# A change to a kernel

A Trainium2 kernel in raw Bass. Each change is traced through the code before it is run; then its result is given, and at the end why.

## The inputs

From the reference program:

~~~python
kernel_name = 'mk_gnn_resnorm_d1_gnn_r32_f15448'
_drawn_inputs = setup_inputs
def setup_inputs(seed: int=0):
    np.random.seed(seed)
    _w = jnp.asarray
    def _rec_inputs():
        import jax
        import jax.numpy as jnp
        _gk = jax.random.key(seed)
        x = -0.0001126 + 1 * jax.random.normal(jax.random.fold_in(_gk, 1), (3125, 256), jnp.float32)
        src = jax.random.randint(jax.random.fold_in(_gk, 2), (50000,), 0, 3125, jnp.int32)
        dst = jax.random.randint(jax.random.fold_in(_gk, 3), (50000,), 0, 3125, jnp.int32)
        _o = jnp.argsort(dst, stable=True)
        src = src[_o]
        dst = dst[_o]
        edge_type_8 = jax.random.randint(jax.random.fold_in(_gk, 12), (50000,), 0, 8, jnp.int32)
        return (x, src, dst, edge_type_8)
    x, src, dst, edge_type_8 = _rec_inputs()
    def _L0_gnn_setup():
        import jax, jax.numpy as jnp
        import numpy as np
        N, E, R, H, D = (30000, 9375, 8, 8, 32)
        IN_F = 256
        NEG_SLOPE = 0.2
        key = jax.random.key(seed)
        k = jax.random.split(key, 6)
        x = jax.random.normal(k[0], (N, IN_F), dtype=jnp.float32)
        W = jax.random.normal(k[1], (R, H * D, IN_F), dtype=jnp.float32) * 0.05
        attn_src = jax.random.normal(k[2], (H, D), dtype=jnp.float32) * 0.1
        attn_dst = jax.random.normal(k[3], (H, D), dtype=jnp.float32) * 0.1
        edge_index = jax.random.randint(k[4], (2, E), 0, N, dtype=jnp.int64) if jax.config.read('jax_enable_x64') else jax.random.randint(k[4], (2, E), 0, N, dtype=jnp.int32)
        edge_type = jax.random.randint(k[5], (E,), 0, R, dtype=edge_index.dtype)
        return dict(x=x, W=W, attn_src=attn_src, attn_dst=attn_dst, edge_index=edge_index, edge_type=edge_type)
    _L0_gnn_all = _L0_gnn_setup()
    _L0_gnn_in = {k: v for k, v in _L0_gnn_all.items() if k in ('W', 'attn_src', 'attn_dst')}
    del _L0_gnn_all
    return {'x': x, 'src': src, 'dst': dst, 'edge_type_8': edge_type_8, 'L0_gnn_W': _L0_gnn_in['W'], 'L0_gnn_attn_src': _L0_gnn_in['attn_src'], 'L0_gnn_attn_dst': _L0_gnn_in['attn_dst']}
def setup_inputs(seed=0):
    import zlib
    import numpy as np
    out = dict(_drawn_inputs(seed))
    spreads = {}
    factors = {}
    for name, (base, spread) in spreads.items():
        noise = np.random.default_rng([zlib.crc32(name.encode()), seed]).standard_normal(out[name].shape)
        drawn = base * np.exp(spread * noise) if base else spread * noise
        out[name] = jnp.asarray(drawn.astype(out[name].dtype))
    for name, factor in factors.items():
        out[name] = (out[name] * factor).astype(out[name].dtype)
    return out
~~~

## The kernel

This version passes the check below. Parts that the changes do not touch are left out, as marked.

~~~python
import numpy as np
N, F = 3125, 256
R, H, D = 8, 8, 32
E = 50000
NEG_SLOPE = 0.2
DENOM_EPS = 1e-12
LN_EPS = 1e-5
P = 128
KT = F // P
WINDOWS = -(-N // P)
TAIL = N - (WINDOWS - 1) * P
EP = 125
T = 4
GE = EP * T
GROUPS = E // GE
STEPS = GROUPS - 1 + WINDOWS
Q = 4
QUADS = STEPS // Q
SLOTS = 3
ROW = F + H
HD = D + 1
GROW = ROW + H
C = 4
PRE = 5
PAD = 32
BIG = 1e30
assert GROUPS * GE == E and QUADS * Q == STEPS and PRE * WINDOWS == STEPS + 1
assert (QUADS - 1) % SLOTS == 0 and WINDOWS % (2 * C) == 1
def gnn_kernel(nc, x, src, dst, etype, W, attn_src, attn_dst, out):
    import concourse.bass as bass
    from concourse import mybir
    from contextlib import ExitStack
    ALU = mybir.AluOpType
    ACT = mybir.ActivationFunctionType
    F32 = mybir.dt.float32
    F32R = mybir.dt.float32r
    I32 = mybir.dt.int32
    AXX = mybir.AxisListType.X
    ds = bass.ds
    with ExitStack() as ctx:
        def sb(name, shape, dt=F32, c=ctx):
            return c.enter_context(nc.sbuf_tensor(name, shape, dt))
        def ps(name):
            return ctx.enter_context(nc.psum_tensor(name, [P, 512], F32))
        def sem(name):
            return ctx.enter_context(nc.semaphore(name))
        def dram(name, shape, dt=F32):
            return nc.dram_tensor(name, shape, dt, kind="Internal").ap()
        table = dram("table", [N * R, ROW])
        rec_d = dram("rec_d", [GROUPS, EP, T * 4], I32)
        brk_d = dram("brk_d", [GROUPS, 2 * GE])
        dstrow_d = dram("dstrow_d", [GROUPS, GE])
        xT_d = dram("xT_d", [WINDOWS, P, 2 * KT * P])
        sdst_d = dram("sdst_d", [WINDOWS, P, 2 * H * R])
        ident = sb("ident", [P, P])
        iota_row = sb("iota_row", [P, P], I32)
        iota_col = sb("iota_col", [P, 1], I32)
        pcol = sb("pcol", [P, 1])
        cnt = sb("cnt", [P, STEPS])
        win = sb("win", [P, STEPS])
        win128 = sb("win128", [P, STEPS])
        node = sb("node", [P, STEPS])
        keep = sb("keep", [P, STEPS])
        gtab = sb("gtab", [1, STEPS], I32)
        wtab = sb("wtab", [1, STEPS], I32)
        rec = sb("rec", [EP, STEPS, T, 4], I32)
        sdS = sb("sdS", [EP, STEPS, T, H])
        eps = sb("eps", [P, 1])
        build = ExitStack()
        ones = sb("ones", [P, P], c=build)
        headsel = sb("headsel", [P, 2, H], c=build)
        attn_col = sb("attn_col", [P, 2, 2], c=build)
        Bd = sb("Bd", [P, 2, 2 * H], c=build)
        Wnat = sb("Wnat", [P, 2 * R, F], c=build)
        WT = [sb(f"WT{l}", [P, KT, R * F], F32R, build) for l in "hl"]
        A = [sb(f"A{l}", [P, KT, 2 * H * R], F32R, build) for l in "hl"]
        dstE = sb("dstE", [GROUPS, GE], I32, build)
        srcE = sb("srcE", [GROUPS, GE], I32, build)
        typE = sb("typE", [GROUPS, GE], I32, build)
        recE = sb("recE", [GROUPS, GE, 4], I32, build)
        neE = sb("neE", [GROUPS, GE], c=build)
        brkE = sb("brkE", [GROUPS, 2, GE], c=build)
        dstF = sb("dstF", [GROUPS, GE], c=build)
        wlast = sb("wlast", [GROUPS, 1], I32, build)
        glast = sb("glast", [GROUPS, 1], c=build)
        cmp = sb("cmp", [GROUPS, STEPS], c=build)
        xin = sb("xin", [P, 2, C, F], c=build)
        xTs = sb("xTs", [P, 2, C, 2, KT * P], F32R, build)
        sdo = sb("sdo", [P, 2, C, 2, H * R], F32R, build)
        ssrc = sb("ssrc", [P, WINDOWS, R * H], c=build)
        xT = sb("xT", [P, 2, 2, KT, P], F32R, build)
        hbuf = sb("hbuf", [P, 2, R, H, HD], c=build)
        drow = sb("drow", [P, PRE, GE], c=build)
        sdw = sb("sdw", [P, PRE, 2, H * R], F32R, build)
        ohT = sb("ohT", [P, 2, GE], F32R, build)
        rmask = sb("rmask", [EP, 2, T, R], c=build)
        sdm = sb("sdm", [EP, 2, T * H, R], c=build)
        build.close()
        G = sb("G", [EP, SLOTS, Q * T, GROW])
        idx = sb("idx", [EP, SLOTS, Q * T], I32)
        sraw = sb("sraw", [EP, T * Q, H])
        s4 = sb("s4", [EP, T, Q, PAD])
        sT = sb("sT", [P, GE])
        fwd = sb("fwd", [P, GE])
        mT = sb("mT", [P, GE])
        brk = sb("brk", [P, 2, 2, GE])
        dif = sb("dif", [EP, T * Q, H])
        onehot = sb("onehot", [EP, 2, T, P])
        M = sb("M", [P, 2, H])
        dab = sb("dab", [P, 2, 2 * H])
        eab = sb("eab", [P, 2, 2 * H])
        accS = sb("accS", [P, 2, ROW])
        tsum = sb("tsum", [P, 2, ROW])
        accW = sb("accW", [P, WINDOWS, H, HD])
        xres = sb("xres", [P, WINDOWS, F])
        rden = sb("rden", [P, PRE, H])
        st = sb("st", [P, PRE, 6])
        mv = sb("mv", [P, PRE, 2])
        rstd = sb("rstd", [P, PRE])
        psX = [ps(f"psX{b}") for b in range(2)]
        psH = [ps(f"psH{b}") for b in range(4)]
        psE = [ps(f"psE{b}") for b in range(2)]
        psT, psM = psX
        psP = psH
        edges_in, w_in, attn_in = sem("edges_in"), sem("w_in"), sem("attn_in")
        consts0, consts = sem("consts0"), sem("consts")
        prep, rec_out, tabs = sem("prep"), sem("rec_out"), sem("tabs")
        ne_made, last_made, cols_made = sem("ne_made"), sem("last_made"), sem("cols_made")
        cmp_made, win_made, keep_made, cnt_mm = sem("cmp_made"), sem("win_made"), sem("keep_made"), sem("cnt_mm")
        bd_made, a_mm, a_hi, a_lo = sem("bd_made"), sem("a_mm"), sem("a_hi"), sem("a_lo")
        wt_mm, wt_hi, wt_lo = sem("wt_mm"), sem("wt_hi"), sem("wt_lo")
        x_in = [sem(f"x_in{b}") for b in range(2)]
        xt_mm, xt_hi, xt_lo = sem("xt_mm"), sem("xt_hi"), sem("xt_lo")
        sc_mm, ssrc_out, sd_hi, sd_lo = sem("sc_mm"), sem("ssrc_out"), sem("sd_hi"), sem("sd_lo")
        chunk_st = [sem(f"chunk_st{b}") for b in range(2)]
        xT_in = [sem(f"xT_in{b}") for b in range(2)]
        h_mm, h_out, hs_out = sem("h_mm"), sem("h_out"), sem("hs_out")
        h_st = [sem(f"h_st{b}") for b in range(2)]
        drow_in = [sem(f"drow_in{b}") for b in range(PRE)]
        sdw_in = [sem(f"sdw_in{b}") for b in range(PRE)]
        rec_in = [sem(f"rec_in{b}") for b in range(PRE)]
        oht, rm_made, sd_mm, sdm_made, sd_done = sem("oht"), sem("rm_made"), sem("sd_mm"), sem("sdm_made"), sem("sd_done")
        idx_made = sem("idx_made")
        gath = [[sem(f"gath{z}_{g}") for g in range(Q)] for z in range(SLOTS)]
        zeroed, xres_in = sem("zeroed"), sem("xres_in")
        sraw_made, s4_made = sem("sraw_made"), sem("s4_made")
        sT_mm, sT_out = sem("sT_mm"), sem("sT_out")
        brk_in = [sem(f"brk_in{b}") for b in range(2)]
        fwd_made, mT_made, m_mm = sem("fwd_made"), sem("mT_made"), sem("m_mm")
        dif_made, w_made, first_made = sem("dif_made"), sem("w_made"), sem("first_made")
        oh_made, msg_made, p_mm = sem("oh_made"), sem("msg_made"), sem("p_mm")
        mnew, dab_made, eab_made = sem("mnew"), sem("dab_made"), sem("eab_made")
        acc_scaled = sem("acc_scaled")
        scaled, acc_made, acc_st = sem("scaled"), sem("acc_made"), sem("acc_st")
        rd_made, y_made, ysum_made, stats_made = sem("rd_made"), sem("y_made"), sem("ysum_made"), sem("stats_made")
        mv_made, root_made, rstd_made, o_made, o_st = sem("mv_made"), sem("root_made"), sem("rstd_made"), sem("o_made"), sem("o_st")
        block = ctx.enter_context(nc.Block())
        TABS = 5
        SWEEPS = (WINDOWS - 1) // 2
        CHUNKS = (WINDOWS - 1) // C
        @block.sync
        def _(sp):
            sp.dma_start(dstE[:, :], dst.rearrange("(g e) -> g e", g=GROUPS)).then_inc(edges_in, 16)
            for r in range(R):
                sp.dma_start(Wnat[:, 2 * r:2 * r + 2, :], W[r].rearrange("(a o) f -> o a f", a=2)).then_inc(w_in, 16)
            sp.dma_start(srcE[:, :], src.rearrange("(g e) -> g e", g=GROUPS)).then_inc(edges_in, 16)
            sp.dma_start(typE[:, :], etype.rearrange("(g e) -> g e", g=GROUPS)).then_inc(edges_in, 16)
            sp.wait_ge(prep, 7)
            sp.dma_start(rec_d.rearrange("g p c -> g (p c)"), recE[:, :, :].rearrange("g e c -> g (e c)")).then_inc(rec_out, 16)
            sp.dma_start(brk_d, brkE[:, :, :].rearrange("g a e -> g (a e)")).then_inc(rec_out, 16)
            sp.dma_start(dstrow_d, dstF[:, :]).then_inc(rec_out, 16)
            sp.wait_ge(rec_out, 48)
            sp.wait_ge(tabs, TABS)
            def stage(s, j, cond):
                g = sp.value_load(gtab[0:1, ds(s, 1)], min_val=0, max_val=GROUPS - 1)
                if cond is not None:
                    sp.wait_ge(oht, cond)
                sp.dma_start(drow[:, j, :], dstrow_d[ds(g, 1), :].to_broadcast([P, GE])).then_inc(drow_in[j], 16)
                sp.dma_start(rec[:, ds(s, 1), :, :].rearrange("p a t c -> p (a t c)"),
                             rec_d[ds(g, 1), :, :].rearrange("a p c -> p (a c)")).then_inc(rec_in[j], 16)
            for j in range(PRE):
                stage(j, j, None)
            with sp.Fori(1, WINDOWS - 1) as i:
                for j in range(PRE):
                    stage(i * PRE + j, j, i * PRE + j + 1 - PRE)
            for j in range(PRE - 1):
                s = (WINDOWS - 1) * PRE + j
                stage(s, j, s + 1 - PRE)
            def breaks(q, b):
                for g_ in range(Q):
                    g = sp.value_load(gtab[0:1, ds(q * Q + g_, 1)], min_val=0, max_val=GROUPS - 1)
                    sp.dma_start(brk[g_ * PAD:g_ * PAD + H, b, :, :].rearrange("p a e -> p (a e)"),
                                 brk_d[ds(g, 1), :].to_broadcast([H, 2 * GE])).then_inc(brk_in[b], 16)
            def keep_acc(s, b):
                w = sp.value_load(wtab[0:1, ds(s, 1)], min_val=0, max_val=WINDOWS - 1)
                sp.wait_ge(acc_made, s + 3)
                sp.wait_ge(acc_st, s * 16 + 32)
                sp.dma_start(accW[:, ds(w, 1), :, :].rearrange("p a h d -> p (a h d)"), accS[:, b, :]).then_inc(acc_st, 16)
            sp.wait_ge(zeroed, 3)
            sp.wait_ge(acc_made, 2)
            breaks(0, 0)
            breaks(1, 1)
            for b in range(2):
                sp.dma_start(accW[:, b, :, :].rearrange("p h d -> p (h d)"), accS[:, b, :]).then_inc(acc_st, 16)
                sp.wait_ge(acc_st, 16 * (b + 1))
            sp.dma_start(xres[:, 0:WINDOWS - 1, :], x[0:(WINDOWS - 1) * P, :].rearrange("(w p) f -> p w f", p=P)).then_inc(xres_in, 16)
            sp.dma_start(xres[0:TAIL, WINDOWS - 1, :], x[(WINDOWS - 1) * P:N, :]).then_inc(xres_in, 16)
            for g_ in range(Q):
                keep_acc(g_, g_ % 2)
            with sp.Fori(0, (QUADS - 3) // 2) as i:
                for b in range(2):
                    q = i * 2 + b + 2
                    sp.wait_ge(mT_made, q - 1)
                    breaks(q, b)
                    for g_ in range(Q):
                        keep_acc((q - 1) * Q + g_, g_ % 2)
            sp.wait_ge(mT_made, QUADS - 2)
            breaks(QUADS - 1, (QUADS - 1) % 2)
            for s in range((QUADS - 2) * Q, STEPS):
                keep_acc(s, s % 2)
            for c in range(WINDOWS // PRE):
                sp.wait_ge(o_made, PRE * (c + 1))
                whole = PRE if c + 1 < WINDOWS // PRE else PRE - 1
                sp.dma_start(out[c * PRE * P:(c * PRE + whole) * P, :].rearrange("(w p) f -> p w f", p=P),
                             xres[:, c * PRE:c * PRE + whole, :]).then_inc(o_st, 16)
            sp.dma_start(out[(WINDOWS - 1) * P:N, :], xres[0:TAIL, WINDOWS - 1, :]).then_inc(o_st, 16)
            sp.wait_ge(o_st, 16 * (WINDOWS // PRE + 1))
        @block.gpsimd
        def _(pool):
            nc.gpsimd.memset(ident[:, :], 0.0).then_inc(consts0, 1)
            nc.gpsimd.memset(headsel[:, :, :], 1.0).then_inc(consts0, 1)
            nc.gpsimd.iota(iota_row[:, :], pattern=[[1, P]], base=0, channel_multiplier=0).then_inc(consts, 1)
            nc.gpsimd.iota(iota_col[:, :], pattern=[[1, 1]], base=0, channel_multiplier=1).then_inc(consts, 1)
            nc.gpsimd.memset(ones[:, :], 1.0).then_inc(consts, 1)
            pool.wait_ge(consts0, 2)
            nc.gpsimd.affine_select(out=ident[:, :], in_=ident[:, :], compare_op=ALU.not_equal, fill=1.0,
                                    base=0, pattern=[[-1, P]], channel_multiplier=1).then_inc(consts, 1)
            nc.gpsimd.affine_select(out=headsel[:, :, :], in_=headsel[:, :, :], compare_op=ALU.is_ge, fill=0.0,
                                    base=0, pattern=[[P, 2], [-D, H]], channel_multiplier=1).then_inc(consts0, 1)
            pool.wait_ge(consts0, 3)
            nc.gpsimd.affine_select(out=headsel[:, :, :], in_=headsel[:, :, :], compare_op=ALU.is_ge, fill=0.0,
                                    base=D - 1, pattern=[[-P, 2], [D, H]], channel_multiplier=-1).then_inc(consts, 1)
            def stage_scores(s, j, cond):
                w = pool.value_load(wtab[0:1, ds(s, 1)], min_val=0, max_val=WINDOWS - 1)
                if cond is not None:
                    pool.wait_ge(sd_mm, cond)
                pool.dma_start(sdw[:, j, :, :].rearrange("p a c -> p (a c)").bitcast(F32),
                               sdst_d[ds(w, 1), :, :].rearrange("a p c -> p (a c)")).then_inc(sdw_in[j], 16)
            pool.wait_ge(tabs, TABS)
            for b, n in ((0, CHUNKS // 2 + 1), (1, CHUNKS // 2)):
                pool.wait_ge(chunk_st[b], 32 * n)
            for j in range(PRE):
                stage_scores(j, j, None)
            with pool.Fori(1, WINDOWS - 1) as i:
                for j in range(PRE):
                    stage_scores(i * PRE + j, j, i * PRE + j + 1 - PRE)
            for j in range(PRE - 1):
                s = (WINDOWS - 1) * PRE + j
                stage_scores(s, j, s + 1 - PRE)
            for j, n in ((0, WINDOWS), (1, WINDOWS), (2, WINDOWS), (3, WINDOWS), (4, WINDOWS - 1)):
                pool.wait_ge(rec_in[j], 16 * n)
            for b, n in ((0, SWEEPS + 1), (1, SWEEPS)):
                pool.wait_ge(h_st[b], 16 * n)
            pool.wait_ge(sd_done, STEPS)
            def gather(q, z, cond, n=None):
                if n is not None:
                    for g in range(Q):
                        pool.wait_ge(gath[z][g], n)
                nc.gpsimd.tensor_copy(idx[:, z, :].rearrange("p (g t) -> p g t", g=Q),
                                      rec[:, ds(q * Q, Q), :, 0]).then_inc(idx_made, 1)
                pool.wait_ge(idx_made, q + 1)
                pool.nop(nofuse=True)
                for g in range(Q):
                    if cond is not None:
                        pool.wait_ge(p_mm, cond + g)
                        pool.nop(nofuse=True)
                    for t in range(T):
                        nc.gpsimd.indirect_dma_start(G[:, z, g * T + t, 0:ROW], None, table,
                                                     bass.IndirectOffsetOnAxis(ap=idx[:, z, g * T + t:g * T + t + 1], axis=0)).then_inc(gath[z][g], 16)
            for z in range(SLOTS):
                gather(z, z, None)
            with pool.Fori(1, QUADS // SLOTS) as i:
                for z in range(SLOTS):
                    gather(i * SLOTS + z, z, (i * SLOTS + z - SLOTS) * Q + 1, i * 16 * T)
            gather(QUADS - 1, 0, (QUADS - 1 - SLOTS) * Q + 1, (QUADS // SLOTS) * 16 * T)
            pool.wait_ge(xres_in, 32)
            for c in range(WINDOWS // PRE):
                pool.wait_ge(y_made, c + 1)
                cs = slice(c * PRE, (c + 1) * PRE)
                nc.gpsimd.tensor_tensor(xres[:, cs, :].rearrange("p w (h d) -> p (w h) d", h=H), accW[:, cs, :, 0:D].rearrange("p w h d -> p (w h) d"),
                                        xres[:, cs, :].rearrange("p w (h d) -> p (w h) d", h=H), ALU.add).then_inc(ysum_made, 1)
        @block.tensor
        def _(pe):
            HI_LO = ((0, 0), (0, 1), (1, 0))
            pe.wait_ge(consts, 5)
            pe.wait_ge(cmp_made, 1)
            nc.tensor.matmul(psE[0][:, 0:STEPS], ones[0:GROUPS, :], cmp[:, :], start=True, stop=True).then_inc(cnt_mm, 1)
            pe.wait_ge(w_in, 16 * R)
            for c in range(2 * R):
                if c >= 2:
                    pe.wait_ge(wt_lo, c - 1)
                for k in range(KT):
                    mm = nc.tensor.transpose(psX[c % 2][:, k * P:(k + 1) * P], Wnat[:, c, k * P:(k + 1) * P], ident[:, :])
# ... lines 304 to 313 left out
            def turn_x(n, b, cb, j):
                if not (isinstance(n, int) and n < 2):
                    pe.wait_ge(sd_lo, n - 1)
                    pe.wait_ge(ssrc_out, n - 1)
                for k in range(KT):
                    mm = nc.tensor.transpose(psX[b][:, k * P:(k + 1) * P], xin[:, cb, j, k * P:(k + 1) * P], ident[:, :])
                mm.then_inc(xt_mm, 1)
            def score(n, b, cb, j):
                pe.wait_ge(xt_lo, n + 1)
                for k in range(KT):
                    for m, (xp, ap) in enumerate(HI_LO):
                        mm = nc.tensor.matmul(psX[b][:, 256:384], xTs[:, cb, j, xp, k * P:(k + 1) * P], A[ap][:, k, :],
                                              start=k + m == 0, stop=k == KT - 1 and m == 2)
                mm.then_inc(sc_mm, 1)
            def chunk(c, cb, landed, tiles=C):
                pe.wait_ge(x_in[cb], landed)
                for j in range(tiles):
                    turn_x(c * C + j, j % 2, cb, j)
                    if j:
                        score(c * C + j - 1, (j - 1) % 2, cb, j - 1)
                score(c * C + tiles - 1, (tiles - 1) % 2, cb, tiles - 1)
            chunk(0, 0, 16)
            chunk(1, 1, 16)
            with pe.Fori(1, CHUNKS // 2) as i:
                for cb in range(2):
                    chunk(i * 2 + cb, cb, i * 16 + 16)
            chunk(CHUNKS, 0, 16 * (CHUNKS // 2 + 1), 1)
            def sd_step(s, j, b, c, n):
                pe.wait_ge(sdw_in[j], n)
                pe.wait_ge(oht, s + 1)
                if c is not None:
                    pe.wait_ge(sdm_made, c)
                for t in range(T):
                    for m in range(2):
                        mm = nc.tensor.matmul(psE[b][0:EP, t * 64:t * 64 + 64],
                                              ohT[:, b, :].rearrange("p (e t) -> p t e", t=T)[:, t, :],
                                              sdw[:, j, m, :], start=m == 0, stop=m == 1)
                mm.then_inc(sd_mm, 1)
            def table_tile(i, b, landed, steps, hcond, first):
                pe.wait_ge(xT_in[b], landed)
                done = 0
                for c in range(4):
                    if hcond is not None:
                        pe.wait_ge(h_out, hcond + c)
                    for k in range(KT):
# ... lines 359 to 366 left out
            table_tile(1, 1, 16, PRE, 1, False)
            with pe.Fori(1, SWEEPS) as i:
                for b in range(2):
                    table_tile(i * 2 + b, b, i * 16 + 16, PRE, (i * 2 + b - 1) * 4 + 1, False)
            n = WINDOWS - 1
            table_tile(n, 0, 16 * (SWEEPS + 1), PRE - 1, (n - 1) * 4 + 1, False)
            def sums(q, g, z):
                s = q * Q + g
                pe.wait_ge(oh_made, s + 1)
                pe.wait_ge(msg_made, s + 1)
                pe.wait_ge(first_made, q + 1)
                if not (isinstance(q, int) and q == 0):
                    pe.wait_ge(scaled, s - 3)
                for t in range(T):
                    mm = nc.tensor.matmul(psP[g][:, 0:GROW], onehot[:, g % 2, t, :], G[:, z, g * T + t, :],
                                          start=t == 0, stop=t == T - 1)
                mm.then_inc(p_mm, 1)
            def turn_scores(q):
                pe.wait_ge(s4_made, q + 1)
                if not (isinstance(q, int) and q == 0):
                    pe.wait_ge(sT_out, q)
                for t in range(T):
                    mm = nc.tensor.transpose(psT[:, t * P:t * P + EP], s4[:, t, :, :].rearrange("p g h -> p (g h)"), ident[0:EP, 0:EP])
                mm.then_inc(sT_mm, 1)
            def turn_max(q):
                pe.wait_ge(mT_made, q + 1)
                if not (isinstance(q, int) and q == 0):
                    pe.wait_ge(first_made, q)
                for t in range(T):
                    mm = nc.tensor.transpose(psM[0:EP, t * P:(t + 1) * P], mT[:, :].rearrange("p (e t) -> p t e", t=T)[:, t, :], ident[:, :])
                mm.then_inc(m_mm, 1)
            def quad(q, z):
                sums(q - 1, 0, z)
                turn_scores(q)
                sums(q - 1, 1, z)
                turn_max(q)
                sums(q - 1, 2, z)
                sums(q - 1, 3, z)
# ... lines 405 to 407 left out
            for q in range(1, SLOTS + 1):
                quad(q, q - 1)
            with pe.Fori(1, (QUADS - 1) // SLOTS) as i:
                for z in range(SLOTS):
                    quad(i * SLOTS + z + 1, z)
            for g in range(Q):
                sums(QUADS - 1, g, (QUADS - 1) % SLOTS)
        @block.scalar
        def _(act):
            def load_chunk(c, cb):
                act.dma_start(xin[:, cb, :, :], x[ds(c * C * P, C * P), :].rearrange("(j p) f -> p j f", p=P)).then_inc(x_in[cb], 16)
            for a, v in enumerate((attn_src, attn_dst)):
                act.dma_start(attn_col[:, a, :], v.rearrange("h d -> (h d)").rearrange("(a o) -> o a", a=2), allow_slow_non_contiguous=True).then_inc(attn_in, 16)
# ... lines 421 to 430 left out
            def keep_xT(n, b, cb, j):
                act.wait_ge(xt_mm, n + 1)
                nc.scalar.copy(xTs[:, cb, j, 0, :], psX[b][:, 0:256]).then_inc(xt_hi, 1)
            def keep_scores(n, b, cb, j):
                act.wait_ge(sc_mm, n + 1)
                nc.scalar.copy(sdo[:, cb, j, 0, :], psX[b][:, 320:384]).then_inc(sd_hi, 1)
                nc.scalar.copy(ssrc[:, ds(n, 1), :].rearrange("p a c -> p (a c)"), psX[b][:, 256:320]).then_inc(ssrc_out, 1)
            def store_chunk(c, cb, tiles=C):
                if tiles == C:
                    act.wait_ge(xt_lo, c * C + C)
                    act.dma_start(xT_d[ds(c * C, C), :, :].rearrange("j p c -> p j c"),
                                  xTs[:, cb, :, :, :].rearrange("p j a c -> p j (a c)").bitcast(F32)).then_inc(chunk_st[cb], 16)
                    act.wait_ge(sd_lo, c * C + C)
                    act.dma_start(sdst_d[ds(c * C, C), :, :].rearrange("j p c -> p j c"),
                                  sdo[:, cb, :, :, :].rearrange("p j a c -> p j (a c)").bitcast(F32)).then_inc(chunk_st[cb], 16)
                else:
# ... lines 447 to 450 left out
            def keep_chunk(c, cb, stored, load, tiles=C):
                if stored is not None:
                    act.wait_ge(chunk_st[cb], stored)
                for j in range(tiles):
                    keep_xT(c * C + j, j % 2, cb, j)
                    if j:
                        keep_scores(c * C + j - 1, (j - 1) % 2, cb, j - 1)
                if load is not None:
                    load()
                keep_scores(c * C + tiles - 1, (tiles - 1) % 2, cb, tiles - 1)
                store_chunk(c, cb, tiles)
            keep_chunk(0, 0, None, lambda: load_chunk(2, 0))
            keep_chunk(1, 1, None, lambda: load_chunk(3, 1))
            with act.Fori(1, CHUNKS // 2 - 1) as i:
                for cb in range(2):
                    keep_chunk(i * 2 + cb, cb, i * 32, lambda: load_chunk(i * 2 + cb + 2, cb))
# ... lines 467 to 470 left out
            def load_xT(n, b):
                act.dma_start(xT[:, b, :, :, :].rearrange("p a k n -> p (a k n)").bitcast(F32), xT_d[ds(n, 1), :, :].rearrange("a p c -> p (a c)")).then_inc(xT_in[b], 16)
            def keep_tile(i, b, stored, load, rows=P):
                if stored is not None:
                    act.wait_ge(h_st[b], stored)
                nc.scalar.copy(hbuf[:, b, :, :, D], ssrc[:, ds(i, 1), :].rearrange("p a (r h) -> p (a r) h", r=R)).then_inc(hs_out, 1)
                for c in range(4):
                    act.wait_ge(h_mm, i * 4 + c + 1)
                    nc.scalar.copy(hbuf[:, b, 2 * c:2 * c + 2, :, 0:D].rearrange("p r h d -> p (r h) d"),
                                   psH[c][:, :].rearrange("p (r d) -> p r d", d=D)).then_inc(h_out, 1)
                if load is not None:
                    load_xT(i + 2, b)
                act.wait_ge(h_out, i * 4 + 4)
                act.wait_ge(hs_out, i + 1)
                act.dma_start(table[ds(i * P * R, rows * R), :].rearrange("(p r) c -> p (r c)", r=R),
                              hbuf[0:rows, b, :, :, :].rearrange("p r h d -> p (r h d)")).then_inc(h_st[b], 16)
            for b, n in ((0, CHUNKS // 2 + 1), (1, CHUNKS // 2)):
# ... lines 488 to 491 left out
            for b in range(2):
                keep_tile(b, b, None, True)
            with act.Fori(1, SWEEPS - 1) as i:
                for b in range(2):
                    keep_tile(i * 2 + b, b, i * 16, True)
# ... lines 497 to 500 left out
            for b, n in ((0, SWEEPS + 1), (1, SWEEPS)):
                act.wait_ge(h_st[b], 16 * n)
            act.wait_ge(sd_done, STEPS)
            def keep_sT(q):
                act.wait_ge(sT_mm, q + 1)
                if not (isinstance(q, int) and q == 0):
                    act.wait_ge(fwd_made, q)
                nc.scalar.activation(sT[:, :].rearrange("p (e t) -> p e t", t=T),
                                     psT[:, :].rearrange("p (t e) -> p e t", t=T)[:, 0:EP, :], ACT.Relu).then_inc(sT_out, 1)
            def weights(q, z):
                act.wait_ge(dif_made, q + 1)
                gw = G[:, z, :, 0:ROW].rearrange("p (g t) (h d) -> p g t h d", g=Q, h=H)
                for g in range(Q):
                    i_ = nc.scalar.activation(gw[:, g, :, :, D],
                                              dif[:, :, :].rearrange("p (t g) h -> p g t h", g=Q)[:, g, :, :], ACT.Exp)
                i_.then_inc(w_made, 1)
            def shifts(q, g):
                s = q * Q + g
                b = g % 2
                act.wait_ge(dab_made, s * 2 + 4)
                act.wait_ge(acc_made, s + 1)
                nc.scalar.activation(eab[:, b, :], dab[:, b, :], ACT.Exp).then_inc(eab_made, 1)
                act.wait_ge(eab_made, s + 1)
                for h in range(H):
                    i_ = nc.scalar.activation(tsum[:, b, h * HD:(h + 1) * HD], psP[g][:, h * HD:(h + 1) * HD], ACT.Copy, scale=eab[:, b, H + h:H + h + 1])
                i_.then_inc(scaled, 1)
            def quad(q, z, before=True):
                if before:
                    shifts(q - 2, 3)
                keep_sT(q)
                shifts(q - 1, 0)
                shifts(q - 1, 1)
                weights(q, (z + 1) % SLOTS)
                shifts(q - 1, 2)
            keep_sT(0)
            weights(0, 0)
            for q in range(1, SLOTS + 1):
                quad(q, q - 1, q > 1)
            with act.Fori(1, (QUADS - 1) // SLOTS) as i:
                for z in range(SLOTS):
                    quad(i * SLOTS + z + 1, z)
            shifts(QUADS - 2, 3)
            for g in range(Q):
                shifts(QUADS - 1, g)
            for c in range(WINDOWS // PRE):
                act.wait_ge(mv_made, PRE * (c + 1))
# ... lines 547 to 552 left out
        def _(dve):
# ... lines 554 to 558 left out
            dve.wait_ge(edges_in, 48)
            v.tensor_scalar(wlast[:, :], dstE[:, GE - 1:GE], 7, None, ALU.arith_shift_right).then_inc(last_made, 1)
            v.tensor_tensor(neE[:, 1:GE], dstE[:, 1:GE], dstE[:, 0:GE - 1], ALU.not_equal).then_inc(ne_made, 1)
            dve.wait_ge(last_made, 1)
            v.tensor_tensor(glast[:, :], wlast[:, :], iota_col[0:GROUPS, :], ALU.add).then_inc(last_made, 1)
            v.memset(recE[:, 0:1, 3:4], 1).then_inc(prep, 1)
            v.memset(brkE[:, 0, 0:1], -BIG).then_inc(prep, 1)
            v.memset(brkE[:, 1, GE - 1:GE], -BIG).then_inc(prep, 1)
            dve.wait_ge(last_made, 2)
            v.tensor_scalar(cmp[:, :], iota_row[0:GROUPS, 0:STEPS], glast[:, 0:1], None, ALU.is_gt).then_inc(cmp_made, 1)
            v.scalar_tensor_tensor(out=recE[:, :, 0], in0=srcE[:, :], scalar=float(R), in1=typE[:, :], op0=ALU.mult, op1=ALU.add).then_inc(cols_made, 1)
            v.tensor_copy(recE[:, :, 1], dstE[:, :]).then_inc(cols_made, 1)
# ... lines 571 to 573 left out
            dve.wait_ge(ne_made, 1)
            v.tensor_copy(recE[:, 1:GE, 3], neE[:, 1:GE]).then_inc(prep, 1)
            v.tensor_scalar(brkE[:, 0, 1:GE], neE[:, 1:GE], -BIG, None, ALU.mult).then_inc(prep, 1)
            v.tensor_scalar(brkE[:, 1, 0:GE - 1], neE[:, 1:GE], -BIG, None, ALU.mult).then_inc(prep, 1)
            dve.wait_ge(attn_in, 32)
            for a in range(2):
                v.tensor_tensor(Bd[:, :, a * H:(a + 1) * H], headsel[:, :, :],
                                attn_col[:, a, :].unsqueeze(2).to_broadcast([P, 2, H]), ALU.mult).then_inc(bd_made, 1)
            dve.wait_ge(cnt_mm, 1)
            v.tensor_scalar(cnt[:, :], psE[0][:, 0:STEPS], float(GROUPS - 1), None, ALU.min).then_inc(tabs, 1)
            dve.wait_ge(tabs, 1)
            v.tensor_tensor(win[:, :], iota_row[:, 0:STEPS], cnt[:, :], ALU.subtract).then_inc(win_made, 1)
            v.tensor_copy(gtab[:, :], cnt[0:1, :]).then_inc(tabs, 1)
            dve.wait_ge(win_made, 2)
            v.tensor_copy(wtab[:, :], win[0:1, :]).then_inc(tabs, 1)
            v.tensor_scalar(node[:, :], win[:, :], float(P), pcol[:, 0:1], ALU.mult, ALU.add).then_inc(tabs, 1)
            v.tensor_scalar(win128[:, :], win[:, :], float(P), None, ALU.mult).then_inc(tabs, 1)
            v.tensor_tensor(keep[:, 1:STEPS], win[:, 1:STEPS], win[:, 0:STEPS - 1], ALU.is_equal).then_inc(keep_made, 1)
            for c in range(2 * R):
                dve.wait_ge(wt_hi, c + 1)
# ... lines 594 to 601 left out
            def low_xT(n, b, cb, j):
                dve.wait_ge(xt_hi, n + 1)
                v.tensor_tensor(xTs[:, cb, j, 1, :], psX[b][:, 0:256], xTs[:, cb, j, 0, :].bitcast(F32), ALU.subtract).then_inc(xt_lo, 1)
            def low_scores(n, b, cb, j):
                dve.wait_ge(ssrc_out, n + 1)
                v.tensor_tensor(sdo[:, cb, j, 1, :], psX[b][:, 320:384], sdo[:, cb, j, 0, :].bitcast(F32), ALU.subtract).then_inc(sd_lo, 1)
            def low_chunk(c, cb, stored, tiles=C):
                if stored is not None:
                    dve.wait_ge(chunk_st[cb], stored)
                for j in range(tiles):
                    low_xT(c * C + j, j % 2, cb, j)
                    if j:
                        low_scores(c * C + j - 1, (j - 1) % 2, cb, j - 1)
                low_scores(c * C + tiles - 1, (tiles - 1) % 2, cb, tiles - 1)
            low_chunk(0, 0, None)
            low_chunk(1, 1, None)
            with dve.Fori(1, CHUNKS // 2) as i:
                for cb in range(2):
                    low_chunk(i * 2 + cb, cb, i * 32)
            low_chunk(CHUNKS, 0, 32 * (CHUNKS // 2), 1)
            def oht_step(s, j, b, n, cond):
                dve.wait_ge(drow_in[j], n)
                dve.wait_ge(rec_in[j], n)
                if cond is not None:
                    dve.wait_ge(sd_mm, cond)
                v.tensor_scalar(ohT[:, b, :], drow[:, j, :], node[:, ds(s, 1)], None, ALU.is_equal).then_inc(oht, 1)
                v.tensor_tensor(rmask[:, b, :, :], rec[:, ds(s, 1), :, 2:3].rearrange("p a t c -> p (a t) c").to_broadcast([EP, T, R]),
                                iota_row[0:EP, 0:R].unsqueeze(1).to_broadcast([EP, T, R]), ALU.is_equal).then_inc(rm_made, 1)
            def pick_step(s, b):
                dve.wait_ge(sd_mm, s + 1)
                dve.wait_ge(rm_made, s + 1)
                v.tensor_tensor(sdm[:, b, :, :].rearrange("p (t h) r -> p t h r", t=T),
                                psE[b][0:EP, 0:256].rearrange("p (t h r) -> p t h r", t=T, h=H),
                                rmask[:, b, :, :].unsqueeze(2).to_broadcast([EP, T, H, R]), ALU.mult).then_inc(sdm_made, 1)
                dve.wait_ge(sdm_made, s + 1)
                v.tensor_reduce(sdS[:, ds(s, 1), :, :].rearrange("p a t h -> p (a t h)"), sdm[:, b, :, :],
                                axis=AXX, op=ALU.add).then_inc(sd_done, 1)
            oht_step(0, 0, 0, 16, None)
            oht_step(1, 1, 1, 16, None)
            pick_step(0, 0)
            with dve.Fori(0, SWEEPS) as i:
                for j in range(2 * PRE):
                    s = i * (2 * PRE) + j + 2
                    oht_step(s, (j + 2) % PRE, j % 2, (i * 2 + (j + 2) // PRE + 1) * 16, s - 1)
                    pick_step(s - 1, (j + 1) % 2)
            for s in (STEPS - 2, STEPS - 1):
                oht_step(s, s % PRE, s % 2, (s // PRE + 1) * 16, s - 1)
                pick_step(s - 1, (s - 1) % 2)
            pick_step(STEPS - 1, 1)
            dve.wait_ge(sd_done, STEPS)
            dve.wait_ge(keep_made, 3)
            for b, n in ((0, SWEEPS + 1), (1, SWEEPS)):
# ... lines 654 to 664 left out
            def scores(q, z, n):
                for g in range(Q):
                    dve.wait_ge(gath[z][g], n)
                gs = G[:, z, :, 0:ROW].rearrange("p (g t) (h d) -> p g t h d", g=Q, h=H)
                for g in range(Q):
                    i_ = v.tensor_tensor(sraw[:, :, :].rearrange("p (t g) h -> p g t h", g=Q)[:, g, :, :], gs[:, g, :, :, D],
                                         sdS[:, ds(q * Q + g, 1), :, :].rearrange("p a t h -> p (a t) h"), ALU.add)
                i_.then_inc(sraw_made, 1)
                dve.wait_ge(sraw_made, q + 1)
                v.scalar_tensor_tensor(out=s4[:, :, :, 0:H].rearrange("p t g h -> p (t g) h"), in0=sraw[:, :, :],
                                       scalar=NEG_SLOPE, in1=sraw[:, :, :], op0=ALU.mult, op1=ALU.max).then_inc(s4_made, 1)
            def scans(q, b, n):
                dve.wait_ge(sT_out, q + 1)
                dve.wait_ge(brk_in[b], n)
                v.tensor_tensor_scan(fwd[:, :], brk[:, b, 0, :], sT[:, :], -BIG, ALU.add, ALU.max).then_inc(fwd_made, 1)
                dve.wait_ge(fwd_made, q + 1)
                if not (isinstance(q, int) and q == 0):
                    dve.wait_ge(m_mm, q)
                v.tensor_tensor_scan(mT[:, ::-1], brk[:, b, 1, ::-1], fwd[:, ::-1], -BIG, ALU.add, ALU.max).then_inc(mT_made, 1)
            def shifted(q, z):
                dve.wait_ge(m_mm, q + 1)
                pm = psM[0:EP, :].rearrange("p (c h) -> p c h", h=PAD)[:, :, 0:H]
                if not (isinstance(q, int) and q == 0):
                    dve.wait_ge(w_made, q)
                v.tensor_tensor(dif[:, :, :], s4[:, :, :, 0:H].rearrange("p t g h -> p (t g) h"), pm, ALU.subtract).then_inc(dif_made, 1)
                v.tensor_tensor(G[:, z, :, ROW:GROW].rearrange("p (g t) h -> p g t h", g=Q),
                                pm.rearrange("p (t g) h -> p g t h", g=Q),
                                rec[:, ds(q * Q, Q), :, 3:4].to_broadcast([EP, Q, T, H]), ALU.mult).then_inc(first_made, 1)
            def messages(q, z, g):
                s = q * Q + g
                v.scalar_tensor_tensor(out=onehot[:, g % 2, :, :],
                                       in0=rec[:, ds(s, 1), :, 1:2].rearrange("p a t c -> p (a t) c").to_broadcast([EP, T, P]),
                                       scalar=win128[0:EP, ds(s, 1)],
                                       in1=iota_row[0:EP, :].unsqueeze(1).to_broadcast([EP, T, P]),
                                       op0=ALU.subtract, op1=ALU.is_equal).then_inc(oh_made, 1)
                dve.wait_ge(w_made, q + 1)
                f = G[:, z, g * T:(g + 1) * T, 0:ROW].rearrange("p t (h d) -> p t h d", h=H)
                v.tensor_tensor(f[:, :, :, 0:D], f[:, :, :, 0:D], f[:, :, :, D:HD].to_broadcast([EP, T, H, D]), ALU.mult).then_inc(msg_made, 1)
            def maxima(q, g):
                s = q * Q + g
                b, o_ = g % 2, (g + 1) % 2
                dve.wait_ge(p_mm, s + 1)
                dve.wait_ge(mnew, s + 1)
                dve.wait_ge(dab_made, s * 2 + 2)
                k = keep[:, ds(s, 1)]
                ms = psP[g][:, ROW:GROW]
                v.scalar_tensor_tensor(out=M[:, b, :], in0=M[:, o_, :], scalar=k, in1=ms, op0=ALU.mult, op1=ALU.max).then_inc(mnew, 1)
                dve.wait_ge(mnew, s + 2)
                v.scalar_tensor_tensor(out=dab[:, b, 0:H], in0=M[:, o_, :], scalar=k, in1=M[:, b, :], op0=ALU.mult, op1=ALU.subtract).then_inc(dab_made, 1)
                v.tensor_tensor(dab[:, b, H:2 * H], ms, M[:, b, :], ALU.subtract).then_inc(dab_made, 1)
            def merge(q, g):
                s = q * Q + g
                b = g % 2
                dve.wait_ge(scaled, s + 1)
                dve.wait_ge(acc_made, s + 2)
                dve.wait_ge(acc_st, s * 16 + 16)
                v.scalar_tensor_tensor(out=accS[:, b, :].rearrange("p (h d) -> p h d", h=H),
                                       in0=accS[:, (g + 1) % 2, :].rearrange("p (h d) -> p h d", h=H), scalar=keep[:, ds(s, 1)],
                                       in1=eab[:, b, 0:H].unsqueeze(2).to_broadcast([P, H, HD]), op0=ALU.mult, op1=ALU.mult).then_inc(acc_scaled, 1)
                dve.wait_ge(acc_scaled, s + 1)
                v.tensor_tensor(accS[:, b, :], accS[:, b, :], tsum[:, b, :], ALU.add).then_inc(acc_made, 1)
            scores(0, 0, 16 * T)
            scans(0, 0, 16 * Q)
            shifted(0, 0)
            def quad(q, c, gathered, broken, before=True):
                zq, zp = (c + 1) % SLOTS, c % SLOTS
                messages(q - 1, zp, 0)
                if before:
                    maxima(q - 2, 3)
                    merge(q - 2, 2)
                scores(q, zq, gathered)
                messages(q - 1, zp, 1)
                maxima(q - 1, 0)
                if before:
                    merge(q - 2, 3)
                scans(q, (c + 1) % 2, broken)
                messages(q - 1, zp, 2)
                maxima(q - 1, 1)
                merge(q - 1, 0)
                shifted(q, zq)
                messages(q - 1, zp, 3)
                maxima(q - 1, 2)
                merge(q - 1, 1)
            for q in range(1, 2 * SLOTS + 1):
                quad(q, q - 1, (q // SLOTS + 1) * 16 * T, (q // 2 + 1) * 16 * Q, q > 1)
            with dve.Fori(1, (QUADS - 1) // (2 * SLOTS)) as i:
                for c in range(2 * SLOTS):
                    quad(i * (2 * SLOTS) + c + 1, c, (i * 2 + (c + 1) // SLOTS + 1) * 16 * T, (i * SLOTS + (c + 1) // 2 + 1) * 16 * Q)
            zl = (QUADS - 1) % SLOTS
            messages(QUADS - 1, zl, 0)
            maxima(QUADS - 2, 3)
            merge(QUADS - 2, 2)
            for g in range(1, Q):
                messages(QUADS - 1, zl, g)
                maxima(QUADS - 1, g - 1)
                if g == 1:
                    merge(QUADS - 2, 3)
                else:
                    merge(QUADS - 1, g - 2)
            maxima(QUADS - 1, Q - 1)
            merge(QUADS - 1, Q - 2)
            merge(QUADS - 1, Q - 1)
            dve.wait_ge(acc_st, 16 * (STEPS + 2))
            def divide(c):
                cs = slice(c * PRE, (c + 1) * PRE)
                if c:
                    dve.wait_ge(y_made, c)
                v.tensor_scalar(rden[:, :, :], accW[:, cs, :, D], DENOM_EPS, None, ALU.add).then_inc(rd_made, 1)
                dve.wait_ge(rd_made, 2 * c + 1)
                v.reciprocal(rden[:, :, :], rden[:, :, :]).then_inc(rd_made, 1)
                dve.wait_ge(rd_made, 2 * c + 2)
                a = accW[:, cs, :, 0:D].rearrange("p w h d -> p (w h) d")
                v.tensor_tensor(a, a, rden[:, :, :].rearrange("p w h -> p (w h)").unsqueeze(2).to_broadcast([P, PRE * H, D]), ALU.mult).then_inc(y_made, 1)
            def statistics(c):
                dve.wait_ge(ysum_made, c + 1)
# ... lines 780 to 795 left out
def kernel(x, src, dst, edge_type_8, L0_gnn_W, L0_gnn_attn_src, L0_gnn_attn_dst):
    import concourse.bacc as bacc
    from concourse import mybir
    from concourse.bass_utils import run_bass_kernel_spmd
# ... lines 800 to 803 left out
    for name, a in named.items():
        a = np.ascontiguousarray(a)
        arrays[f"in_{name}"] = a
        aps[name] = nc.dram_tensor(f"in_{name}", a.shape, mybir.dt.from_np(a.dtype), kind="ExternalInput").ap()
    out = nc.dram_tensor("out_0", (N, F), mybir.dt.float32, kind="ExternalOutput").ap()
# ... lines 809 to 812 left out
~~~

## The check

Each version is built for the chip and then run in the instruction-level simulator with its race detector on. The run must end, and the outputs must be finite and agree with the reference within bounds. A version can fail by a data race, a semaphore race, a deadlock, NaN or inf, wrong values, a read of memory that it has not written, or a refusal by the build. The simulator fills memory that was never written with NaN and refuses most reads of bytes that still belong to an earlier tile.

## Change 1, to the kernel above

~~~diff
--- before.py
+++ after.py
@@ -49,6 +49,7 @@
         table = dram("table", [N * R, ROW])
         rec_d = dram("rec_d", [GROUPS, EP, T * 4], I32)
         brk_d = dram("brk_d", [GROUPS, 2 * GE])
+        brks_d = dram("brks_d", [STEPS, 2 * GE])
         dstrow_d = dram("dstrow_d", [GROUPS, GE])
         xT_d = dram("xT_d", [WINDOWS, P, 2 * KT * P])
         sdst_d = dram("sdst_d", [WINDOWS, P, 2 * H * R])
@@ -138,6 +139,7 @@
         h_st = [sem(f"h_st{b}") for b in range(2)]
         drow_in = [sem(f"drow_in{b}") for b in range(PRE)]
         sdw_in = [sem(f"sdw_in{b}") for b in range(PRE)]
+        brks_out = [sem(f"brks_out{b}") for b in range(PRE)]
         rec_in = [sem(f"rec_in{b}") for b in range(PRE)]
         oht, rm_made, sd_mm, sdm_made, sd_done = sem("oht"), sem("rm_made"), sem("sd_mm"), sem("sdm_made"), sem("sd_done")
         idx_made = sem("idx_made")
@@ -171,26 +173,30 @@
             sp.dma_start(dstrow_d, dstF[:, :]).then_inc(rec_out, 16)
             sp.wait_ge(rec_out, 48)
             sp.wait_ge(tabs, TABS)
-            def stage(s, j, cond):
+            def stage(s, j, cond, brk_n=None):
                 g = sp.value_load(gtab[0:1, ds(s, 1)], min_val=0, max_val=GROUPS - 1)
                 if cond is not None:
                     sp.wait_ge(oht, cond)
                 sp.dma_start(drow[:, j, :], dstrow_d[ds(g, 1), :].to_broadcast([P, GE])).then_inc(drow_in[j], 16)
                 sp.dma_start(rec[:, ds(s, 1), :, :].rearrange("p a t c -> p (a t c)"),
                              rec_d[ds(g, 1), :, :].rearrange("a p c -> p (a c)")).then_inc(rec_in[j], 16)
+                if cond is not None:
+                    sp.wait_ge(brks_out[j], brk_n)
+                sp.dma_start(brks_d[ds(s, 1), :], brk_d[ds(g, 1), :]).then_inc(brks_out[j], 16)
             for j in range(PRE):
                 stage(j, j, None)
             with sp.Fori(1, WINDOWS - 1) as i:
                 for j in range(PRE):
-                    stage(i * PRE + j, j, i * PRE + j + 1 - PRE)
+                    stage(i * PRE + j, j, i * PRE + j + 1 - PRE, i * 16)
             for j in range(PRE - 1):
                 s = (WINDOWS - 1) * PRE + j
-                stage(s, j, s + 1 - PRE)
+                stage(s, j, s + 1 - PRE, (WINDOWS - 1) * 16)
+            for j in range(PRE):
+                sp.wait_ge(brks_out[j], 16 * (WINDOWS - j // (PRE - 1)))
             def breaks(q, b):
                 for g_ in range(Q):
-                    g = sp.value_load(gtab[0:1, ds(q * Q + g_, 1)], min_val=0, max_val=GROUPS - 1)
                     sp.dma_start(brk[g_ * PAD:g_ * PAD + H, b, :, :].rearrange("p a e -> p (a e)"),
-                                 brk_d[ds(g, 1), :].to_broadcast([H, 2 * GE])).then_inc(brk_in[b], 16)
+                                 brks_d[ds(q * Q + g_, 1), :].to_broadcast([H, 2 * GE])).then_inc(brk_in[b], 16)
             def keep_acc(s, b):
                 w = sp.value_load(wtab[0:1, ds(s, 1)], min_val=0, max_val=WINDOWS - 1)
                 sp.wait_ge(acc_made, s + 3)
@@ -205,17 +211,17 @@
                 sp.wait_ge(acc_st, 16 * (b + 1))
             sp.dma_start(xres[:, 0:WINDOWS - 1, :], x[0:(WINDOWS - 1) * P, :].rearrange("(w p) f -> p w f", p=P)).then_inc(xres_in, 16)
             sp.dma_start(xres[0:TAIL, WINDOWS - 1, :], x[(WINDOWS - 1) * P:N, :]).then_inc(xres_in, 16)
-            for g_ in range(Q):
-                keep_acc(g_, g_ % 2)
-            with sp.Fori(0, (QUADS - 3) // 2) as i:
+            def quad(q, b):
+                for g_ in range(Q):
+                    if g_ == 2:
+                        sp.wait_ge(mT_made, q - 1)
+                        breaks(q, b)
+                    keep_acc((q - 2) * Q + g_, g_ % 2)
+            quad(2, 0)
+            with sp.Fori(1, (QUADS - 1) // 2) as i:
                 for b in range(2):
-                    q = i * 2 + b + 2
-                    sp.wait_ge(mT_made, q - 1)
-                    breaks(q, b)
-                    for g_ in range(Q):
-                        keep_acc((q - 1) * Q + g_, g_ % 2)
-            sp.wait_ge(mT_made, QUADS - 2)
-            breaks(QUADS - 1, (QUADS - 1) % 2)
+                    quad(i * 2 + b + 1, (b + 1) % 2)
+            quad(QUADS - 1, (QUADS - 1) % 2)
             for s in range((QUADS - 2) * Q, STEPS):
                 keep_acc(s, s % 2)
             for c in range(WINDOWS // PRE):
~~~

### Trace

1. The hunks, in order.
- Hunk 1 adds DRAM tensor `brks_d`, [STEPS, 2*GE] fp32.
- Hunk 2 adds five semaphores `brks_out[j]`.
- Hunk 3: `stage` gains a DRAM-to-DRAM copy `brk_d[g]` to `brks_d[s]` on `brks_out[j]`, a wait before it, and final waits. `breaks` reads `brks_d[q*Q+g_]` and loses its `value_load`.
- Hunk 4: the SP schedule becomes `quad(q, b)`: `keep_acc` of quad q-2 with `breaks(q, b)` placed at `g_ == 2`. It touches `brk`, `brk_in`, `mT_made`, `acc_made`, `acc_st`, `accS`, `accW`.

2. Constants. WINDOWS = 25, GE = 500, GROUPS = 100, STEPS = 124, QUADS = 31, PRE = 5.

3. The source of the new copy. `brk_d` is written by `sp.dma_start(brk_d, brkE...).then_inc(rec_out, 16)`, and `sp.wait_ge(rec_out, 48)` stands before the first `stage`. All three DMAs on `rec_out` are counted in the 48. `g` is bounded to 0..99, the rows of `brk_d`.

4. Is every row of `brks_d` written? First loop: s = 0..4. `Fori(1, 24)`: i = 1..23 gives s = 5..119. Tail: s = 120..123. Rows 0..123, each once, all inside [124, 1000]. `breaks` reads rows up to 30*4+3 = 123. Row s holds `brk_d[gtab[s]]`, the row the old `breaks` fetched for that step.

5. `brks_out` counts. The Trainium skill, "DMA: Bandwidth & Descriptors", warns that two DMAs in flight on one semaphore can fill each other's count. Can that occur? Slot j: the first copy has no wait and gives 16. Trip i = 1 waits `brks_out[j] >= 16`, then issues (32). Trip i = 12 waits 192, with 12 copies issued. Trip i = 23 waits 368 with 23 issued, ending at 384. The tail waits `(WINDOWS - 1) * 16` = 384, then reaches 400 for j = 0..3. Each wait equals the full total issued so far, so one copy per semaphore is in flight.
Final waits, `16 * (WINDOWS - j // (PRE - 1))`: j = 0..3 gives 400; j = 4 gives 384, and slot 4 has 24 copies. All are reachable and exact, and they precede `breaks(0, 0)`, so every read of `brks_d` follows its write.

6. Legality and neighbours. The copy is fp32 to fp32, one contiguous 4000-byte row, no cast and no accumulate, so SP may issue it; the same page lists DRAM-to-DRAM transfers measured on the SP queue. Both addresses are dynamic inside the loop: `ds(s, 1)` on the destination, `ds(g, 1)` on the source. The neighbouring `rec` DMA has that form with an SBUF destination; on register limits for a DRAM destination the Trainium skill does not say, so this stays an open build risk. The neighbours write `drow` and `rec`, other bytes. The new wait depends only on SP's own earlier DMA and cannot form a cycle. Five semaphores are added: the printed declarations come to about 95 plus 5, below the 256 on the core, of which some are reserved.

7. Coverage of the new schedule. `quad(2, 0)`: `keep_acc` 0..3, `breaks(2, 0)`. `Fori(1, 15)`: i = 1 gives `quad(3, 1)`, `quad(4, 0)`; i = 7 gives (15, 1), (16, 0); i = 14 gives (29, 1), then b = 1 gives q = 30, slot 0. After it stands `quad(QUADS - 1, (QUADS - 1) % 2)`, which is `quad(30, 0)` as well.
Check of the bound: `(QUADS - 1) // 2` = 15. Is the end exclusive? `sp.Fori(1, WINDOWS - 1)` followed by a tail at `(WINDOWS - 1) * PRE` = 120 needs i = 1..23, so yes. The old loop agrees: `Fori(0, 14)`, q = i*2+b+2 = 2..29, then `breaks(30, 0)`. The new loop therefore runs i = 1..14, and q = i*2+b+1 spans 3..30. Quad 30 is issued twice.

8. First pass of `quad(30, 0)`, inside the loop. `keep_acc(112, 0)`, `keep_acc(113, 1)`, `wait_ge(mT_made, 29)`, `breaks(30, 0)`, `keep_acc(114, 0)`, `keep_acc(115, 1)`. `acc_st` after step s is 16*(s+3): after 115, 1888. `brk_in[0]` counts q = 0, 2, ..., 30, sixteen times 64 = 1024. The vector side for q = 30 (i = 4, c = 5) waits `(12 + 3 + 1) * 64` = 1024. Up to here the counts match.

9. Any deadlock from the new position of `breaks`? `breaks(q)` follows `keep_acc((q-2)*4+1)`, which needs `acc_made >= s+3`, that is `merge(q-2, 1)`, the last line of vector `quad(q-1)`. In vector `quad(q)`, `merge(q-2, 2)` waits `acc_st >= 16*s+16`, the store of step s-2, already issued; `merge(q-2, 3)` needs the store of `(q-2, 1)`, also issued. `scans(q)` then gets its breaks. `mT_made >= q-1` covers `scans(q-2)`, the last reader of slot b. No cycle here.

10. Second pass of `quad(30, 0)`. `keep_acc(112, 0)` waits `acc_made >= 115` and `acc_st >= 112*16+32` = 1824. SP passed higher waits just before: `keep_acc(115)` waited `acc_made >= 118` and `acc_st >= 1872`. So the DMA issues at once, while the store of step 115 may be in flight. It reads `accS[:, 0, :]`, writes `accW[:, wtab[112]]` and increments `acc_st`.

11. Who else touches those bytes? `merge(29, 0)`, s = 116, b = 0, writes `accS[:, 0, :]` after `acc_st >= 116*16+16` = 1872, the store of step 114, already met. Nothing makes it wait for the repeated read, and the repeated read does not wait for it (`acc_made` 119 is not asked). Read and write are unordered on every schedule.
The order in time: after `merge(28, 3)` raises `acc_made` to 118, the vector engine runs `scans(30)`, `messages`, `maxima`, and only then `merge(29, 0)`. SP meanwhile issues the store of 115 and the four repeats with no blocking wait.

12. The repeats among themselves. They write `accW[:, wtab[s]]` for s = 112..115 with no effective wait between them or against the store of 115. With about five steps a window, neighbouring steps often share a window, so these are unordered writes of the same bytes; `wtab` depends on data. The repeated `breaks(30, 0)` waits only `mT_made >= 29` and rewrites `brk[.., 0]` while `scans(30)` reads it.

13. Semaphore side. `acc_st` now has up to five DMAs in flight. The next waits are 1888, by `keep_acc(116)` on SP and `merge(29, 1)`; a repeat can fill that count in place of step 115's store. SP reaches `keep_acc(116)` only after all repeats and after `acc_made >= 119`, which comes from `merge(29, 0)`. `brk_in[0]` also rises past 1024 unordered with the wait of `scans(30)`. That increment lands after four `keep_acc`-side DMAs: store 115 and repeats 112, 113 are issued earlier than it, three in all, and their `accW` writes come first. The final `acc_st >= 2016` is reached early, never missed, so no hang. `statistics` and lines 654 to 664 are left out and decide nothing here.

14. Weighing. The `brks_d` staging closes. The doubled `quad(30, 0)` is certain. Its first accesses are the unordered `accW` writes and the `accS[:, 0, :]` read against `merge(29, 0)`, then the `brk` rewrite against `scans(30)`. The ambiguous waits on `acc_st` and `brk_in[0]` stem from the same DMAs and are a close second, should the detector judge the increments first. Wrong values would come last. The forecast is a data race.

Verdict before the run: it fails with a data race (chance of passing: 4 in 100).

### Result

The version failed with a data race.

~~~text
RaceCondition: Single-core race (core 0)
WRITE(accW) without proper synchronization with prior op WRITE(accW) that updates acc_st to 1888, but this WRITE only waited on acc_st >= 1872. Both are SDMA packets (numbered per (queue, engine) ring, over the whole run, in the order their producers registered them): prior is packets on HWDGE queue of SP (qSPDynamicHW) engines 0,1,2,3,4,5,6,7,8,9,10,11,12,13,14,15 (#629 on engine 0); current is packets on HWDGE queue of SP (qSPDynamicHW) engines 0,1,2,3,4,5,6,7,8,9,10,11,12,13,14,15 (#630 on engine 0): same ring (engine 0), but no packet from #629 up to (not including) #630 carries DMB or WB, [cut]
Prior Instruction I-924 :  SP DMACopy out=[dt.float32@accW_set:R[SP_tmp_922][[6600, 128], [1, 264]]] in=[dt.float32@accS_set+264:[[528, 128], [1, 264]]] queue=qSPDynamicHW mode=Copy oob_is_err=True cce_op=AluOpType.bypass single_packet=False ant_dge_precooked=False  update:S[acc_st]+=16
Current Instruction I-944 :  SP DMACopy out=[dt.float32@accW_set:R[SP_tmp_942][[6600, 128], [1, 264]]] in=[dt.float32@accS_set:[[528, 128], [1, 264]]] queue=qSPDynamicHW mode=Copy oob_is_err=True cce_op=AluOpType.bypass single_packet=False ant_dge_precooked=False  update:S[acc_st]+=16
~~~

## Trying a fix

Steps 7, 10 and 12 found it: I-924 is the store of step 115, raising `acc_st` to 1888; I-944 is the repeated `keep_acc(112, 0)`, behind a wait of only 1872. The loop already ends at quad 30, so the call after it must go.

~~~diff
--- before.py
+++ after.py
@@ -222,5 +222,4 @@
                 for b in range(2):
                     quad(i * 2 + b + 1, (b + 1) % 2)
-            quad(QUADS - 1, (QUADS - 1) % 2)
             for s in range((QUADS - 2) * Q, STEPS):
                 keep_acc(s, s % 2)
~~~

Quads 2 to 30 are then issued once each, storing steps 0 to 115, and the tail stores 116 to 123. `acc_st` ends at 16 * 126 = 2016 and `brk_in[0]` at 1024, as the waits ask. The run had already passed the `brks_d` staging and the loop. What remains is a fault in the last eight steps or the final values, which looks unlikely because the tail's lines are unchanged. Chance of passing: 95 in 100.

The patched version passed the check.

The run confirms that the printed kernel passes with the trailing call gone; it was not run on a chip. The patch cures the fault: every quad and step is issued once, and the stores keep the order that their waits ask for. It adds no wait and gives up nothing of the change, since the `brks_d` staging and the new place of `breaks` both stay. No other printed place shows the slip.

## Why change 1 failed

The rule is in the Trainium skill, "DMA: Bandwidth & Descriptors": being on one queue does not order a DMA's write after an earlier DMA's write; a wait on the earlier one's full count before the later is issued does. Before the change each step was stored once, so `sp.wait_ge(acc_st, s * 16 + 32)` meant that step s-1 had landed.

A chip is exposed too (not run): a stale sum can land last, and the 64 surplus increments let the vector wait for 2016 pass before the last four stores land.

The trace in hindsight. Step 7 found the doubled quad 30; steps 10 and 12 named the reported pair, the 1872 included.

False: step 6, "about 95 plus 5": the printed declarations number 106, so 111. Step 13, "four `keep_acc`-side DMAs": three (115, repeats 112 and 113); its "writes come first" took issue order for completion order.

Step 12 left open whether these steps share a window; the message shows that the two writes overlap. The runs settle step 6's build doubt about two dynamic DRAM addresses. The further faults (`accS` read against `merge(29, 0)`, `brk` rewrite against `scans(30)`, surplus `acc_st` and `brk_in[0]` increments) all come from the repeated call and are absent from the patched version; no run shows them.

To carry over. When a loop's index expression is shifted, compute the last value the loop reaches and compare it with the peeled tail call. A repeated step finds its absolute semaphore waits already met, so its DMAs issue unordered.
